# Removal of the unused bf16 `blank` tile from the GpSimd constant setup, with the constant count adjusted

A Trainium2 kernel in raw Bass, reviewed for correctness before it was run.

## The reference

~~~python
import numpy as np
import jax
import jax.numpy as jnp
def _softmax(x, axis=-1):
    return jax.nn.softmax(x, axis=axis)
def _gelu(x):
    return jax.nn.gelu(x, approximate=True)
def _silu(x):
    return jax.nn.silu(x)
def _sigmoid(x):
    return jax.nn.sigmoid(x)
def _layernorm(x, axis=-1, eps=1e-05):
    m = jnp.mean(x, axis=axis, keepdims=True)
    v = jnp.var(x, axis=axis, keepdims=True)
    return (x - m) / jnp.sqrt(v + eps)
def _scatter_add(tgt, idx, src, axis=0):
    return tgt.at[idx].add(src)
def _segment_sum(src, seg, n):
    return jax.ops.segment_sum(src, seg, n)
kernel_name = 'mk_metaformer_d1_conv_nchw512_r4_27f5c6'
def setup_inputs(seed: int=0):
    np.random.seed(seed)
    _w = jnp.asarray
    def _rec_inputs():
        import jax
        import jax.numpy as jnp
        _gk = jax.random.key(seed)
        x = 1.648e-05 + 1 * jax.random.normal(jax.random.fold_in(_gk, 1), (8, 128, 48, 48), jnp.float32)
        return x
    x = _rec_inputs()
    def _L0_conv_setup():
        import jax, jax.numpy as jnp
        import numpy as np
        HEADS = 8
        EMBED = 128
        def _feature(t):
            return jax.nn.elu(t) + 1.0
        def _to_multihead(t, heads):
            n, c, h, w = t.shape
            t = t.reshape(n, heads, c // heads, h * w)
            return jnp.transpose(t, (0, 1, 3, 2))
        def _linear_causal_numerator(Q, K, V):
            n, heads, L, dk = Q.shape
            dv = V.shape[-1]
            Qs = jnp.moveaxis(Q, 2, 0)
            Ks = jnp.moveaxis(K, 2, 0)
            Vs = jnp.moveaxis(V, 2, 0)
            S0 = jnp.zeros((n, heads, dk, dv), Q.dtype)
            def step(S, qkv):
                q, k, v = qkv
                S = S + k[..., :, None] * v[..., None, :]
                o = jnp.einsum('nhk,nhkv->nhv', q, S)
                return (S, o)
            _, outs = jax.lax.scan(step, S0, (Qs, Ks, Vs))
            return jnp.moveaxis(outs, 0, 2)
        key = jax.random.key(seed)
        k0, k1, k2 = jax.random.split(key, 3)
        x = jax.random.normal(k0, (8, 128, 48, 48), dtype=jnp.float32)
        scale = 1.0 / np.sqrt(512.0)
        Wq = jax.random.normal(k1, (128, 128), dtype=jnp.float32) * scale
        bq = jnp.zeros((128,), dtype=jnp.float32)
        Wkv = jax.random.normal(k2, (256, 128), dtype=jnp.float32) * scale
        bkv = jnp.zeros((256,), dtype=jnp.float32)
        return {'x': x, 'Wq': Wq, 'bq': bq, 'Wkv': Wkv, 'bkv': bkv}
    _L0_conv_all = _L0_conv_setup()
    _L0_conv_in = {k: v for k, v in _L0_conv_all.items() if k in ('Wq', 'bq', 'Wkv', 'bkv')}
    del _L0_conv_all
    def _L0_ffn_setup():
        import jax, jax.numpy as jnp
        import numpy as np
        B, C, IN_LEN, OUT_LEN, E, TOP_K, N_I = (1, 2048, 128, 128, 8, 2, 16)
        key = jax.random.key(seed)
        ks = jax.random.split(key, 8)
        w = lambda k, shape, sc=0.02: jax.random.normal(k, shape, dtype=jnp.float32) * sc
        return {'x': jax.random.normal(ks[0], (B, C, IN_LEN), dtype=jnp.float32), 'Ins_tk': jax.random.normal(ks[1], (B, N_I, OUT_LEN), dtype=jnp.float32), 'gate_w': w(ks[2], (IN_LEN, E)), 'expert_w': w(ks[3], (E, IN_LEN, OUT_LEN)), 'expert_b': jnp.zeros((E, OUT_LEN), dtype=jnp.float32), 'gamma_w': w(ks[4], (E, OUT_LEN)), 'beta_w': w(ks[5], (E, OUT_LEN, OUT_LEN)), 'rmod_w': w(ks[6], (OUT_LEN, E))}
    _L0_ffn_all = _L0_ffn_setup()
    _L0_ffn_in = {k: v for k, v in _L0_ffn_all.items() if k in ('Ins_tk', 'gate_w', 'expert_w', 'expert_b', 'gamma_w', 'beta_w', 'rmod_w')}
    del _L0_ffn_all
    return {'x': x, 'L0_conv_Wq': _L0_conv_in['Wq'], 'L0_conv_bq': _L0_conv_in['bq'], 'L0_conv_Wkv': _L0_conv_in['Wkv'], 'L0_conv_bkv': _L0_conv_in['bkv'], 'L0_ffn_Ins_tk': _L0_ffn_in['Ins_tk'], 'L0_ffn_gate_w': _L0_ffn_in['gate_w'], 'L0_ffn_expert_w': _L0_ffn_in['expert_w'], 'L0_ffn_expert_b': _L0_ffn_in['expert_b'], 'L0_ffn_gamma_w': _L0_ffn_in['gamma_w'], 'L0_ffn_beta_w': _L0_ffn_in['beta_w'], 'L0_ffn_rmod_w': _L0_ffn_in['rmod_w']}
def reference(x, L0_conv_Wq, L0_conv_bq, L0_conv_Wkv, L0_conv_bkv, L0_ffn_Ins_tk, L0_ffn_gate_w, L0_ffn_expert_w, L0_ffn_expert_b, L0_ffn_gamma_w, L0_ffn_beta_w, L0_ffn_rmod_w):
    import jax
    import jax.numpy as jnp
    def _L0_conv_ref(x, Wq, bq, Wkv, bkv):
        import jax, jax.numpy as jnp
        import numpy as np
        HEADS = 8
        EMBED = 128
        def _feature(t):
            return jax.nn.elu(t) + 1.0
        def _to_multihead(t, heads):
            n, c, h, w = t.shape
            t = t.reshape(n, heads, c // heads, h * w)
            return jnp.transpose(t, (0, 1, 3, 2))
        def _linear_causal_numerator(Q, K, V):
            n, heads, L, dk = Q.shape
            dv = V.shape[-1]
            Qs = jnp.moveaxis(Q, 2, 0)
            Ks = jnp.moveaxis(K, 2, 0)
            Vs = jnp.moveaxis(V, 2, 0)
            S0 = jnp.zeros((n, heads, dk, dv), Q.dtype)
            def step(S, qkv):
                q, k, v = qkv
                S = S + k[..., :, None] * v[..., None, :]
                o = jnp.einsum('nhk,nhkv->nhv', q, S)
                return (S, o)
            _, outs = jax.lax.scan(step, S0, (Qs, Ks, Vs))
            return jnp.moveaxis(outs, 0, 2)
        n, _, h, w = x.shape
        q = jnp.einsum('nchw,oc->nohw', x, Wq) + bq[None, :, None, None]
        kv = jnp.einsum('nchw,oc->nohw', x, Wkv) + bkv[None, :, None, None]
        K_, V_ = (kv[:, :EMBED], kv[:, EMBED:])
        Q = _feature(_to_multihead(q, HEADS))
        K = _feature(_to_multihead(K_, HEADS))
        V = _to_multihead(V_, HEADS)
        den = 1.0 / (jnp.einsum('nhld,nhld->nhl', Q, jnp.cumsum(K, axis=1)) + 1e-10)
        num = _linear_causal_numerator(Q, K, V)
        out = num * den[..., None]
        out = jnp.transpose(out, (0, 1, 3, 2)).reshape(n, -1, h, w)
        return out
    def _L0_ffn_ref(x, Ins_tk, gate_w, expert_w, expert_b, gamma_w, beta_w, rmod_w):
        import jax, jax.numpy as jnp
        import numpy as np
        B, C, IN_LEN, OUT_LEN, E, TOP_K, N_I = (1, 2048, 128, 128, 8, 2, 16)
        Bx, Cx, L = x.shape
        xf = x.reshape(-1, L)
        ins = Ins_tk[0]
        router_gamma = jnp.mean(ins @ rmod_w, axis=0)
        logits = xf @ gate_w + router_gamma
        probs = jax.nn.softmax(logits.astype(jnp.float32), axis=-1)
        rw, sel = jax.lax.top_k(probs, TOP_K)
        combine = jnp.sum(jax.nn.one_hot(sel, E, dtype=rw.dtype) * rw[..., None], axis=1)
        gam = jnp.mean(ins @ gamma_w.T, axis=0)
        bet = jnp.einsum('nh,ehd->ed', ins, beta_w) / N_I
        eo = jnp.einsum('nl,eld->end', xf, expert_w) + expert_b[:, None, :]
        mod = gam[:, None, None] * eo + bet[:, None, :]
        out = jnp.einsum('ne,end->nd', combine, mod)
        return out.reshape(Bx, Cx, OUT_LEN)
    def _gn(v, G=32, eps=1e-05):
        B_, C_, H_, W_ = v.shape
        g = v.reshape(B_, G, C_ // G, H_, W_)
        m = jnp.mean(g, axis=(2, 3, 4), keepdims=True)
        s = jnp.var(g, axis=(2, 3, 4), keepdims=True)
        return ((g - m) / jnp.sqrt(s + eps)).reshape(v.shape)
    def _ln_c(v, eps=1e-06):
        m = jnp.mean(v, axis=1, keepdims=True)
        s = jnp.var(v, axis=1, keepdims=True)
        return (v - m) / jnp.sqrt(s + eps)
    def _ln_t(v, eps=1e-05):
        m = jnp.mean(v, axis=-1, keepdims=True)
        s = jnp.var(v, axis=-1, keepdims=True)
        return (v - m) / jnp.sqrt(s + eps)
    def _to_tokens(v):
        B_, C_, H_, W_ = v.shape
        return v.reshape(B_, C_, H_ * W_).transpose(0, 2, 1)
    def _from_tokens(t, like):
        B_, C_, H_, W_ = like.shape
        return t.transpose(0, 2, 1).reshape(B_, C_, H_, W_)
    x = x + _L0_conv_ref(_ln_c(x), L0_conv_Wq, L0_conv_bq, L0_conv_Wkv, L0_conv_bkv)
    t = _to_tokens(x)
    t = t + _L0_ffn_ref(_ln_t(t), L0_ffn_Ins_tk, L0_ffn_gate_w, L0_ffn_expert_w, L0_ffn_expert_b, L0_ffn_gamma_w, L0_ffn_beta_w, L0_ffn_rmod_w)
    x = _from_tokens(t, x)
    return x
_drawn_inputs = setup_inputs
def setup_inputs(seed=0):
    import zlib
    import numpy as np
    out = dict(_drawn_inputs(seed))
    spreads = {'L0_conv_bq': (0.0, 0.8), 'L0_conv_bkv': (0.0, 0.1), 'L0_ffn_expert_b': (0.0, 2.0)}
    factors = {'L0_ffn_Ins_tk': 8.0,
     'L0_ffn_gate_w': 8.0,
     'L0_ffn_expert_w': 8.0,
     'L0_ffn_gamma_w': 8.0,
     'L0_ffn_beta_w': 8.0,
     'L0_ffn_rmod_w': 8.0}
    for name, (base, spread) in spreads.items():
        noise = np.random.default_rng([zlib.crc32(name.encode()), seed]).standard_normal(out[name].shape)
        drawn = base * np.exp(spread * noise) if base else spread * noise
        out[name] = jnp.asarray(drawn.astype(out[name].dtype))
    for name, factor in factors.items():
        out[name] = (out[name] * factor).astype(out[name].dtype)
    return out
~~~

## The kernel before

This version passed the check below.

Parts that the change does not touch are left out, as marked.

~~~python
from contextlib import ExitStack
import concourse.bass as bass
from concourse import mybir
F32 = mybir.dt.float32
F32R = mybir.dt.float32r
ALU = mybir.AluOpType
ACT = mybir.ActivationFunctionType
AX = mybir.AxisListType.X
IMAGES, CH, TOKENS = 8, 128, 48 * 48
HEADS, HD = 8, 16
EXPERTS, INSTR = 8, 16
T = 128
SUB = 64
U = 4
CHUNKS = TOKENS // T
PAR = IMAGES // U
GROUPS = PAR * CHUNKS
PAIRS = HEADS // 2
PAIR = 2 * HD
WIDE = T + EXPERTS
IN_G = 3
ROWS = 32
BIG = 1.0e30
ROOT = CH ** -0.5
FIRST_WEIGHTS, REST_WEIGHTS = 5, 7
CONSTS = 19
FIRST_DVE = 4 + 5 + 4
REST_DVE = 9 + 8 + 1 + 3
class Group:
    def __init__(self, half, par, edge):
        self.half, self.par, self.edge, self.i = half, par, edge, half * PAR + par
def program(nc, x_d, wq_d, bq_d, wkv_d, bkv_d, ins_d, gate_d, ew_d, eb_d, gamma_d, beta_d, rmod_d, out_d):
    ctx = ExitStack()
    with ctx:
        def sb(name, shape, dtype=F32):
            return ctx.enter_context(nc.sbuf_tensor(name, shape, dtype))
        def ps(name, banks):
            return ctx.enter_context(nc.psum_tensor(name, [128, 512 * banks], F32))
        def sem(name):
            return ctx.enter_context(nc.semaphore(name))
        ident = sb("ident", [128, 128])
        tri = sb("tri", [128, T])
        tri64 = sb("tri64", [128, SUB])
        heads_mask = sb("heads_mask", [128, 128])
        mask32 = sb("mask32", [128, PAIR])
        parity = sb("parity", [128, 2])
        order = sb("order", [128, U, EXPERTS])
        centre = sb("centre", [128, 128])
        mean_ins = sb("mean_ins", [INSTR, 128])
        minus_half = sb("minus_half", [128, U])
        eps = sb("eps", [128, 2, U])
        place = sb("place", [EXPERTS, 2, 128])
        blank = sb("blank", [128, 32], mybir.dt.bfloat16)
        sel_rows = sb("sel_rows", [128, 2])
        sel = sb("sel", [128, 2, 128], F32R)
        w_raw = sb("w_raw", [128, 3, 128])
        w_t = sb("w_t", [128, 384])
        w_qkv = sb("w_qkv", [128, 384])
        w_high = sb("w_high", [128, 384], F32R)
        w_low = sb("w_low", [128, 384], F32R)
        b_qkv = sb("b_qkv", [128, 384])
        gate_raw = sb("gate_raw", [128, EXPERTS])
        cent_gate = sb("cent_gate", [128, WIDE])
        rmod = sb("rmod", [128, EXPERTS])
        router_b = sb("router_b", [128, EXPERTS])
        ins = sb("ins", [INSTR, 128])
        ins_mean = sb("ins_mean", [128, 128])
        gamma_raw = sb("gamma_raw", [EXPERTS, 128])
        gamma_t = sb("gamma_t", [128, EXPERTS])
        gamma_all = sb("gamma_all", [128, EXPERTS])
        gamma_col = sb("gamma_col", [EXPERTS, 1])
        beta_raw = sb("beta_raw", [128, EXPERTS, 128])
        beta_t = sb("beta_t", [128, EXPERTS])
        e_bias_raw = sb("e_bias_raw", [EXPERTS, 128])
        e_bias = sb("e_bias", [EXPERTS, 128])
        eb_high = sb("eb_high", [128, 128], F32R)
        eb_low = sb("eb_low", [128, 128])
        eb_rows = sb("eb_rows", [128, 128], F32R)
        e_raw = sb("e_raw", [128, EXPERTS, 128])
        e_w = sb("e_w", [128, EXPERTS, 128])
        pause = sb("pause", [128, 1])
        x = sb("x", [128, PAR, U, T])
        x_res = sb("x_res", [128, PAR, U, T])
        x_high = sb("x_high", [128, PAR, U, T], F32R)
        x_low = sb("x_low", [128, PAR, U, T], F32R)
        bn = sb("bn", [128, U, 6])
        mv1 = sb("mv1", [128, PAR, U, 2])
        ve1 = sb("ve1", [128, U])
        rstd1 = sb("rstd1", [128, PAR, U])
        qkv = sb("qkv", [128, PAR, U, 384])
        ex = sb("ex", [128, U, 256])
        feat = sb("feat", [128, PAR, U, 256])
        k_sum = sb("k_sum", [128, U, HEADS, HD])
        qk = sb("qk", [128, U, 128])
        den = sb("den", [128, U, HEADS])
        den1 = sb("den1", [128, U, HEADS])
        rden = sb("rden", [128, U, HEADS])
        qn = sb("qn", [128, U, 128])
        v_pad = sb("v_pad", [128, PAR, U, HEADS, PAIR])
        k_t = sb("k_t", [128, PAR, U, T])
        q_t = sb("q_t", [128, PAR, U, T])
        q_eo = sb("q_eo", [128, PAR, U, 2, T])
        probs = sb("probs", [128, PAR, PAIRS, U, 2, SUB])
        kv_new = sb("kv_new", [128, 2, U, PAIR])
        state = sb("state", [128, IMAGES, PAIR])
        middle = sb("middle", [128, PAR, U, PAIR])
        x1 = sb("x1", [128, PAR, U, T])
        squares = sb("squares", [128, U, 128])
        ss = sb("ss", [128, PAR, U])
        ve2 = sb("ve2", [128, U])
        rstd2 = sb("rstd2", [128, PAR, U])
        lg_raw = sb("lg_raw", [128, U, EXPERTS])
        lg0 = sb("lg0", [128, U, EXPERTS])
        lg = sb("lg", [128, U, EXPERTS])
        lgm = sb("lgm", [128, U, EXPERTS])
        lg2 = sb("lg2", [128, U, EXPERTS])
        top = sb("top", [128, 4, U])
        rank = sb("rank", [128, U, EXPERTS])
        equal = sb("equal", [128, U, EXPERTS])
        rank2 = sb("rank2", [128, U, EXPERTS])
        hot = sb("hot", [128, 3, U, EXPERTS])
        pexp = sb("pexp", [128, U, EXPERTS])
        picked = sb("picked", [128, U, EXPERTS])
        psum_ = sb("psum_", [128, 2, U])
        weight = sb("weight", [128, U, 2, EXPERTS])
        coef4 = sb("coef4", [128, U, 4, 2, 2 * EXPERTS], F32R)
        coef_t = sb("coef_t", [128, PAR, U * T], F32R)
        spread = sb("spread", [128, 2, 512])
        xs = sb("xs", [128, PAR, EXPERTS, U * T])
        o = sb("o", [128, PAR, U, T])
        wide_a, wide_b = ps("wide_a", 2), ps("wide_b", 2)
        bank_g, bank_o = ps("bank_g", 1), ps("bank_o", 1)
        num = ps("num", 2)
        w_bank = [wide_a[:, 0:512], wide_a[:, 512:1024], wide_b[:, 0:512], wide_b[:, 512:1024]]
        names = ("consts setup first_loaded rest_loaded first_pe first_dve rest_pe rest_dve "
                 "xt_done proj0 proj1 proj2 proj3 kt_done qt_done scores_done kv_done inter_done values_done "
                 "x1c_done ct_done bias_done spread0 spread1 out_done "
                 "bn_done stats_done qkv0 qkv1 qkv2 qkv3 feat0 feat1 den_sum den_eps rden_done prob0 prob1 kv_masked "
                 "x1_done product logits maximum under ranks rank_max largest others others_max equal_done ranks2 "
                 "rank2_max second both_done picked_done exp_sum exp_inv coef_done scale_done "
                 "scaled0 scaled1 scaled2 scaled3 o_done "
                 "x_high_done ex0 ex1 v_even v_odd k_first k_evac q_evac q_even q_odd squares_done lg_done pexp_done "
                 "coef_high ct_evac spread_evac spread_evac0 "
                 "x_low_done ve1_done rstd1_done cumsum qk_done qn_done middle_done state_done ve2_done rstd2_done "
                 "coef_low turn").split()
        S = {n: sem(n) for n in names}
        x_loaded = [sem(f"x_loaded{b}") for b in range(PAR)]
        r_loaded = [sem(f"r_loaded{b}") for b in range(PAR)]
        stored = [sem(f"stored{b}") for b in range(PAR)]
        def dram(d, g):
            return d[U * g.par:U * g.par + U, :, bass.ds(g.half * T, T)].rearrange("n p t -> p n t")
        def need(eng, name, count):
            if isinstance(count, int):
                count = min(count, GROUPS)
            if not isinstance(count, int) or count > 0:
                eng.wait_ge(S[name], count)
        def flat(v):
            return v.rearrange("p u t -> p (u t)")
        def steps(eng, step, depth):
            def at_edge(k):
                def at(age):
                    n = k - age
                    return Group(n // PAR, n % PAR, True) if 0 <= n < GROUPS else None
                return at
            def at_loop(t, j):
                def at(age):
                    return Group(t + (j - age) // PAR, (j - age) % PAR, False)
                return at
            first = (depth + 4) // PAR
            for k in range(first * PAR):
                step(at_edge(k))
            with eng.Fori(first, CHUNKS) as t:
                for j in range(PAR):
                    step(at_loop(t, j))
            for k in range(GROUPS, GROUPS + depth):
                step(at_edge(k))
        block = ctx.enter_context(nc.Block())
        @block.sync
        def _(sp):
            def load_x(g):
                need(sp, "xt_done", g.i - 1)
                need(sp, "x_low_done", g.i - 1)
                sp.dma_start(x[:, g.par], dram(x_d, g)).then_inc(x_loaded[g.par], 16)
            def load_later(g):
                if not g.edge or g.half > 0:
                    load_x(g)
            def load_residual(g):
                need(sp, "x1_done", g.i - 1)
                sp.dma_start(x_res[:, g.par], dram(x_d, g)).then_inc(r_loaded[g.par], 16)
            def store(g):
                need(sp, "o_done", g.i + 1)
                sp.dma_start(dram(out_d, g), o[:, g.par]).then_inc(stored[g.par], 16)
            for b in range(PAR):
                load_x(Group(0, b, True))
                if b == 0:
                    weights = [
                        (w_raw[:, 0], wq_d), (w_raw[:, 1], wkv_d[0:128]), (w_raw[:, 2], wkv_d[128:256]),
                        (b_qkv[:, 0:128], bq_d.partition_broadcast(128)),
                        (b_qkv[:, 128:384], bkv_d.partition_broadcast(128)),
                        (gate_raw[:], gate_d), (rmod[:], rmod_d), (ins[:], ins_d[0]), (gamma_raw[:], gamma_d),
                        (e_bias_raw[:], eb_d), (beta_raw[:], beta_d.rearrange("e h d -> h e d")),
                        (e_raw[:], ew_d.rearrange("e l d -> l e d")),
                    ]
                    assert len(weights) == FIRST_WEIGHTS + REST_WEIGHTS
                    for n, (dst, src) in enumerate(weights):
                        sp.dma_start(dst, src).then_inc(S["first_loaded" if n < FIRST_WEIGHTS else "rest_loaded"], 16)
            def step(at):
                g = at(0)
                if g:
                    load_later(g)
                g = at(7)
                if g:
                    store(g)
                g = at(3)
                if g:
                    load_residual(g)
            steps(sp, step, 7)
            for b in range(PAR):
                sp.wait_ge(stored[b], 16 * CHUNKS)
        @block.gpsimd
        def _(pool):
            tt = nc.gpsimd.tensor_tensor
            def made(instruction):
                instruction.then_inc(S["consts"], 1)
            def select(out, width, base, step=-1):
                return nc.gpsimd.affine_select(out=out, in_=out, compare_op=ALU.not_equal, fill=1.0, base=base,
                                               pattern=[[step, width]], channel_multiplier=1)
            for n, (t, v) in enumerate(((ident, 0.0), (tri, 1.0), (heads_mask, 1.0), (place, 0.0), (sel_rows, 0.0))):
                nc.gpsimd.memset(t[:], v).then_inc(S["setup"], 1)
            pool.wait_ge(S["setup"], 5)
            made(select(ident[:], 128, 0))
            made(nc.gpsimd.affine_select(out=tri[:], in_=tri[:], compare_op=ALU.is_ge, fill=0.0, base=0,
                                         pattern=[[1, T]], channel_multiplier=-1))
            blocks = heads_mask[:].rearrange("p (h d) -> p h d", d=HD)
            nc.gpsimd.affine_select(out=blocks, in_=blocks, compare_op=ALU.is_ge, fill=0.0, base=0,
                                    pattern=[[-HD, HEADS], [0, HD]], channel_multiplier=1).then_inc(S["setup"], 1)
            pool.wait_ge(S["setup"], 6)
            made(nc.gpsimd.affine_select(out=blocks, in_=blocks, compare_op=ALU.is_ge, fill=0.0, base=HD - 1,
                                         pattern=[[HD, HEADS], [0, HD]], channel_multiplier=-1))
            for e in range(EXPERTS):
                made(nc.gpsimd.memset(order[:, :, e:e + 1], float(EXPERTS - e)))
            made(nc.gpsimd.memset(mean_ins[:], 1.0 / INSTR))
            made(nc.gpsimd.memset(minus_half[:], -0.5))
            made(nc.gpsimd.memset(eps[:, 0], 1e-6))
            made(nc.gpsimd.memset(eps[:, 1], 1e-5))
            made(nc.gpsimd.memset(v_pad[:, 0], 0.0))
            made(nc.gpsimd.memset(v_pad[:, 1], 0.0))
            made(nc.gpsimd.memset(state[:], 0.0))
            done = 6
            for k in range(2):
                for r in range(4):
                    for part in range(2):
                        row = ROWS * r + r + 4 * k + 2 * EXPERTS * part
                        select(sel_rows[:, k:k + 1], 1, -row, 0).then_inc(S["setup"], 1)
                        done += 1
                        pool.wait_ge(S["setup"], done)
            for n, first in ((0, EXPERTS), (0, 3 * EXPERTS), (1, ROWS + EXPERTS)):
                select(place[:, n], 128, first).then_inc(S["setup"], 1)
                done += 1
                pool.wait_ge(S["setup"], done)
            made(nc.gpsimd.memset(blank[:], 0.0))
            pool.wait_ge(S["consts"], CONSTS)
            def x_low_part(g):
                need(pool, "x_high_done", g.i + 1)
                need(pool, "proj3", g.i - 1)
                tt(x_low[:, g.par], x[:, g.par], x_high[:, g.par].bitcast(F32), ALU.subtract)\
                    .then_inc(S["x_low_done"], 1)
            def deviation1(g):
                need(pool, "rstd1_done", g.i)
                need(pool, "stats_done", g.i + 1)
                need(pool, "qkv3", g.i - 1)
                tt(ve1[:], mv1[:, g.par, :, 1], eps[:, 0], ALU.add).then_inc(S["ve1_done"], 1)
                need(pool, "ve1_done", g.i + 1)
                tt(rstd1[:, g.par], ve1[:], minus_half[:], ALU.pow).then_inc(S["rstd1_done"], 1)
            def cumulative_keys(g):
                need(pool, "qk_done", g.i)
                f = feat[:, g.par].rearrange("p u (s h d) -> p u s h d", s=2, d=HD)
                need(pool, "feat0", g.i + 1)
                need(pool, "feat1", g.i + 1)
                tt(k_sum[:, :, 1], f[:, :, 1, 0], f[:, :, 1, 1], ALU.add).then_inc(S["cumsum"], 1)
                for h in range(2, HEADS):
                    pool.wait_ge(S["cumsum"], (HEADS - 1) * g.i + h - 1)
                    tt(k_sum[:, :, h], k_sum[:, :, h - 1], f[:, :, 1, h], ALU.add).then_inc(S["cumsum"], 1)
            def query_keys(g):
                pool.wait_ge(S["cumsum"], (HEADS - 1) * (g.i + 1))
                need(pool, "k_first", g.i + 1)
                need(pool, "den_sum", g.i)
                tt(qk[:], k_sum[:].rearrange("p u h d -> p u (h d)"), feat[:, g.par, :, 0:128], ALU.mult)\
                    .then_inc(S["qk_done"], 1)
            def normalised_queries(g):
                need(pool, "rden_done", g.i + 1)
                need(pool, "qt_done", g.i)
                tt(qn[:].rearrange("p u (h d) -> p u h d", d=HD),
                   feat[:, g.par, :, 0:128].rearrange("p u (h d) -> p u h d", d=HD),
                   rden[:].unsqueeze(3).broadcast_to([128, U, HEADS, HD]), ALU.mult).then_inc(S["qn_done"], 1)
            def middle_state(g):
                need(pool, "kv_masked", g.i + 1)
                need(pool, "inter_done", g.i - 1)
                need(pool, "state_done", g.i - 1)
                tt(middle[:, g.par], state[:, U * g.par:U * g.par + U], kv_new[:, 0], ALU.add)\
                    .then_inc(S["middle_done"], 1)
            def next_state(g):
                need(pool, "middle_done", g.i + 1)
                need(pool, "inter_done", g.i + 1)
                tt(state[:, U * g.par:U * g.par + U], middle[:, g.par], kv_new[:, 1], ALU.add)\
                    .then_inc(S["state_done"], 1)
            def deviation2(g):
                need(pool, "rstd2_done", g.i)
                need(pool, "squares_done", g.i + 1)
                need(pool, "scale_done", g.i - 1)
                tt(ve2[:], ss[:, g.par], eps[:, 1], ALU.add).then_inc(S["ve2_done"], 1)
                need(pool, "ve2_done", g.i + 1)
                tt(rstd2[:, g.par], ve2[:], minus_half[:], ALU.pow).then_inc(S["rstd2_done"], 1)
            def coef_low_part(g):
                need(pool, "coef_high", g.i + 1)
                need(pool, "ct_done", g.i)
                tt(coef4[:, :, :, 1], weight[:].rearrange("p u s e -> p u (s e)").unsqueeze(2)
                   .broadcast_to([128, U, 4, 2 * EXPERTS]), coef4[:, :, :, 0].bitcast(F32), ALU.subtract)\
                    .then_inc(S["coef_low"], 1)
            def scale_pair(g, pair, evac, done):
                need(pool, evac, g.i + 1)
                need(pool, "x1_done", g.i + 1)
                need(pool, "out_done", g.i - 1)
                tt(xs[:, g.par, 2 * pair:2 * pair + 2], spread[:], flat(x1[:, g.par]).unsqueeze(1)
                   .broadcast_to([128, 2, U * T]), ALU.mult).then_inc(S[done], 1)
            def step(at):
                g = at(5)
                if g:
                    scale_pair(g, 3, "spread_evac", "scaled3")
                g = at(0)
                if g:
                    x_low_part(g)
                g = at(4)
                if g:
                    deviation2(g)
                g = at(2)
                if g:
                    cumulative_keys(g)
                g = at(3)
                if g:
                    middle_state(g)
                g = at(4)
                if g:
                    coef_low_part(g)
                g = at(2)
                if g:
                    query_keys(g)
                g = at(0)
                if g:
                    deviation1(g)
                g = at(3)
                if g:
                    next_state(g)
                g = at(2)
                if g:
                    normalised_queries(g)
            pool.wait_ge(S["consts"], CONSTS)
            steps(pool, step, 5)
        @block.scalar
        def _(act):
            copy = ACT.Copy
            def x_high_part(g):
                act.wait_ge(x_loaded[g.par], 16 * (g.half + 1))
                need(act, "proj3", g.i - 1)
                need(act, "x_low_done", g.i - 1)
                nc.scalar.activation(x_high[:, g.par], x[:, g.par], copy).then_inc(S["x_high_done"], 1)
            def exponentials(g, h):
                need(act, f"qkv{2 * h}", g.i + 1)
                need(act, f"qkv{2 * h + 1}", g.i + 1)
                need(act, f"feat{h}", g.i)
                nc.scalar.activation(ex[:, 2 * h:2 * h + 2], qkv[:, g.par, 2 * h:2 * h + 2, 0:256], ACT.Exp,
                                     bias=-1.0).then_inc(S[f"ex{h}"], 1)
            def padded_values(g, e, done):
                for u in range(U):
                    need(act, f"qkv{u}", g.i + 1)
                need(act, "values_done", g.i - 1)
                v = qkv[:, g.par, :, 256:384].rearrange("p u (g e d) -> p u g e d", e=2, d=HD)[:, :, :, e]
                nc.scalar.activation(v_pad[:, g.par, :, e::2, HD * e:HD * e + HD], v, copy).then_inc(S[done], 1)
            def first_keys(g):
                need(act, "feat0", g.i + 1)
                need(act, "feat1", g.i + 1)
                need(act, "qk_done", g.i)
                nc.scalar.activation(k_sum[:, :, 0], feat[:, g.par, :, 128:128 + HD], copy).then_inc(S["k_first"], 1)
            def keys(g):
                need(act, "kt_done", g.i + 1)
                need(act, "scores_done", g.i - 1)
                nc.scalar.activation(flat(k_t[:, g.par]), bank_g[:], copy).then_inc(S["k_evac"], 1)
            def queries(g):
                need(act, "qt_done", g.i + 1)
                need(act, "inter_done", g.i - 1)
                nc.scalar.activation(flat(q_t[:, g.par]), bank_g[:], copy).then_inc(S["q_evac"], 1)
            def masked_queries(g, e, done):
                need(act, "qt_done", g.i + 1)
                need(act, "scores_done", g.i - 1)
                nc.scalar.activation(q_eo[:, g.par, :, e], bank_g[:].rearrange("p (u t) -> p u t", t=T), copy,
                                     scale=parity[:, e:e + 1]).then_inc(S[done], 1)
            def sum_squares(g):
                need(act, "squares_done", g.i)
                need(act, "x1c_done", g.i + 1)
                need(act, "ve2_done", g.i - 1)
                for u in range(U):
                    src = bank_g[:, WIDE * u:WIDE * u + T] if u < IN_G else w_bank[3][:, 0:T]
                    last = nc.scalar.activation(squares[:, u], src, ACT.Square, scale=ROOT,
                                                accum_out=ss[:, g.par, u:u + 1])
                last.then_inc(S["squares_done"], 1)
            def raw_logits(g):
                need(act, "x1c_done", g.i + 1)
                need(act, "product", g.i)
                wide = bank_g[:, 0:WIDE * IN_G].rearrange("p (u t) -> p u t", t=WIDE)
                nc.scalar.activation(lg_raw[:, 0:IN_G], wide[:, :, T:WIDE], copy)
                nc.scalar.activation(lg_raw[:, IN_G], w_bank[3][:, T:WIDE], copy).then_inc(S["lg_done"], 1)
            def router_exp(g):
                need(act, "under", g.i + 1)
                need(act, "picked_done", g.i)
                need(act, "exp_sum", g.i)
                nc.scalar.activation(pexp[:], lgm[:], ACT.Exp).then_inc(S["pexp_done"], 1)
            def coef_high_part(g):
                need(act, "scale_done", g.i + 1)
                need(act, "coef_low", g.i)
                need(act, "ct_done", g.i)
                nc.scalar.activation(coef4[:, :, :, 0], weight[:].rearrange("p u s e -> p u (s e)").unsqueeze(2)
                                     .broadcast_to([128, U, 4, 2 * EXPERTS]), copy).then_inc(S["coef_high"], 1)
            def coefs(g):
                need(act, "ct_done", g.i + 1)
                need(act, "spread1", g.i - 1)
                need(act, "bias_done", g.i - 1)
                nc.scalar.activation(coef_t[:, g.par], bank_g[:], copy).then_inc(S["ct_evac"], 1)
            def spread_pair(g, bank, scaled, done):
                need(act, "spread1", g.i + 1)
                need(act, scaled, g.i)
                nc.scalar.activation(spread[:].rearrange("p n t -> p (n t)"), bank[:], copy).then_inc(S[done], 1)
            def step(at):
                g = at(3)
                if g:
                    exponentials(g, 1)
                g = at(5)
                if g:
                    sum_squares(g)
                    raw_logits(g)
                g = at(3)
                if g:
                    padded_values(g, 0, "v_even")
                g = at(4)
                if g:
                    masked_queries(g, 0, "q_even")
                    masked_queries(g, 1, "q_odd")
                g = at(5)
                if g:
                    router_exp(g)
                g = at(4)
                if g:
                    queries(g)
                g = at(3)
                if g:
                    first_keys(g)
                g = at(0)
                if g:
                    x_high_part(g)
                g = at(2)
                if g:
                    exponentials(g, 0)
# ... lines 462 to 467 left out
                if g:
                    keys(g)
                    padded_values(g, 1, "v_odd")
            act.wait_ge(S["consts"], CONSTS)
            act.wait_ge(S["first_dve"], FIRST_DVE)
            steps(act, step, 5)
        @block.vector
        def _(dve):
# ... lines 476 to 499 left out
            def rest_of_weights():
                done = [0]
                def make(instruction):
                    instruction.then_inc(S["rest_dve"], 1)
                    done[0] += 1
                dve.wait_ge(S["consts"], CONSTS)
                dve.wait_ge(S["rest_loaded"], 16 * REST_WEIGHTS)
                dve.wait_ge(S["rest_pe"], 1)
# ... lines 508 to 750 left out
        def _(pe):
# ... lines 752 to 761 left out
            def rest_of_weights():
                pe.wait_ge(S["consts"], CONSTS)
                pe.wait_ge(S["rest_loaded"], 16 * REST_WEIGHTS)
                transpose(num[:, 0:EXPERTS], gamma_raw[:], ident[0:EXPERTS, 0:EXPERTS])
# ... lines 766 to 1065 left out
_NAMES = ["x", "L0_conv_Wq", "L0_conv_bq", "L0_conv_Wkv", "L0_conv_bkv", "L0_ffn_Ins_tk", "L0_ffn_gate_w",
          "L0_ffn_expert_w", "L0_ffn_expert_b", "L0_ffn_gamma_w", "L0_ffn_beta_w", "L0_ffn_rmod_w"]
def kernel(**inputs):
# ... lines 1069 to 1073 left out
    for name in _NAMES:
# ... lines 1075 to 1078 left out
        args.append(nc.dram_tensor("in_" + name, a.shape, mybir.dt.from_np(a.dtype), kind="ExternalInput").ap())
    out = nc.dram_tensor("out", (IMAGES, CH, TOKENS), F32, kind="ExternalOutput").ap()
# ... lines 1081 to 1084 left out
~~~

## The change

The change removes `blank`, a small zeroed bf16 tile that no shown engine code reads, together with the GpSimd memset that filled it. `CONSTS` drops from 19 to 18 so that every engine waiting for the constants still waits for exactly the number of increments GpSimd issues. The setup gets one instruction shorter, a little SBUF is freed, and the arithmetic is left alone.

~~~diff
--- before.py
+++ after.py
@@ -22,9 +22,9 @@
 ROWS = 32
 BIG = 1.0e30
 ROOT = CH ** -0.5
 FIRST_WEIGHTS, REST_WEIGHTS = 5, 7
-CONSTS = 19
+CONSTS = 18
 FIRST_DVE = 4 + 5 + 4
 REST_DVE = 9 + 8 + 1 + 3
 class Group:
     def __init__(self, half, par, edge):
@@ -49,9 +49,8 @@
         mean_ins = sb("mean_ins", [INSTR, 128])
         minus_half = sb("minus_half", [128, U])
         eps = sb("eps", [128, 2, U])
         place = sb("place", [EXPERTS, 2, 128])
-        blank = sb("blank", [128, 32], mybir.dt.bfloat16)
         sel_rows = sb("sel_rows", [128, 2])
         sel = sb("sel", [128, 2, 128], F32R)
         w_raw = sb("w_raw", [128, 3, 128])
         w_t = sb("w_t", [128, 384])
@@ -257,9 +256,8 @@
             for n, first in ((0, EXPERTS), (0, 3 * EXPERTS), (1, ROWS + EXPERTS)):
                 select(place[:, n], 128, first).then_inc(S["setup"], 1)
                 done += 1
                 pool.wait_ge(S["setup"], done)
-            made(nc.gpsimd.memset(blank[:], 0.0))
             pool.wait_ge(S["consts"], CONSTS)
             def x_low_part(g):
                 need(pool, "x_high_done", g.i + 1)
                 need(pool, "proj3", g.i - 1)
~~~

## The check

The check is the build for the chip, then a run in the instruction-level simulator with its race detector on. The run must end, and the outputs must be finite and agree with the reference within bounds. The ways it can end:

A. it passes
B. a data race: two accesses to the same memory (SBUF, PSUM or DRAM) that nothing orders, a PSUM bank conflict among them
C. a semaphore race: a wait that different increments can meet, or an increment or clear that is not ordered with a wait and can change what the wait sees
D. deadlock or hang: instructions wait on each other for ever, whether the build finds the cycle, the simulator stops, or the run times out
E. NaN or inf turns up in an output or on the way
F. wrong values: finite, but they differ from the reference by more than the check allows
G. a read of memory that was never written or still holds another tile's data, or an access out of bounds
H. the build refuses the kernel: no space, an operand or instruction that the hardware rules do not allow, or a check of the builder such as low-precision accumulation
I. the chip stops the program with an error

## The review, before the run

**Counts.** The remaining `made(...)` calls are:
- `ident`, `tri` and the second `heads_mask` select: 3
- eight `order` columns: 11
- `mean_ins`: 12
- `minus_half`: 13
- two `eps` rows: 15
- two `v_pad` halves: 17
- `state`: 18

`CONSTS = 18` is therefore reachable. GpSimd, ScalarE, VectorE and TensorE all use the symbol in their shown waits, so no count deadlock follows.

**Names and space.** No shown line reads `blank`. A leftover use in the omitted code would be a NameError at build, which is unlikely. Later tiles move by 64 bytes per partition, which keeps 4-byte alignment and frees space.

**What count 18 now means.** GpSimd builds `sel_rows` and `place` after the `state` memset. These selects increment `setup`, not `consts`. There are 16 on `sel_rows` (2 × 4 × 2) and 3 on `place`, so `done` runs from 6 to 25, with `pool.wait_ge(S["setup"], done)` after each one.

In the old code `made(nc.gpsimd.memset(blank[:], 0.0))` came after the wait for `setup` 25. The nineteenth `consts` increment could not occur before all 19 selects had finished. `consts >= 19` thus published `place` and `sel_rows` to the other engines, although `blank` itself carried no data.

In the new code the eighteenth increment comes from `state`, before the first of those 19 selects. `consts >= 18` says nothing about them. The later `pool.wait_ge(S["consts"], CONSTS)` orders only GpSimd itself.

**Readers.** `place` and `sel_rows` are raw material for the rest of the weights: `place` for the expert-bias rows, `sel_rows` for `sel`. The heads of both `rest_of_weights` functions are shown. TensorE waits `consts >= CONSTS` and `rest_loaded >= 16 * REST_WEIGHTS`. VectorE adds `rest_pe >= 1`. The DMA count is independent of GpSimd, and `rest_pe` comes from TensorE, which stands behind the same weak waits. No shown wait on another engine names `setup`.

**What could still order them.** GpSimd issues `x_low_part` of group 0 only after the `setup` 25 wait. An engine that has waited for `x_low_done >= 1` is therefore ordered after the selects. If TensorE calls `rest_of_weights` only after its first projection, the race is closed transitively, and VectorE inherits the order through `rest_pe`. The first/rest split makes such interleaving plausible, but the call sites are omitted. The explicit `consts` waits at the head of both functions read as the intended publication. A wait on `setup` in omitted code would also close the race.

**If it is open.** The race detector would see GpSimd's `affine_select` writes to `place` or `sel_rows` unordered with TensorE or VectorE reads. Slow weight DMAs might make the values right in practice, but the accesses would still be unordered. Both tiles are memset first under `setup`, so NaN is less likely than a partly built selector.

**Checked and safe.**
- ScalarE starts earlier, but the `v_pad` zeros it depends on are among the 18.
- `state`, `eps` and `minus_half` are also among the 18, and GpSimd's own wait covers them.
- `sel_rows` and `place` selects remain serialised against each other by `setup`.
- The `x_low`, `state`, `middle` and `coef4` handshakes are unchanged.
- PSUM use, shapes, dtypes and numerics are unchanged.

The least trusted place is the gap between the last `place` select and `pool.wait_ge(S["consts"], CONSTS)`: nothing there now tells another engine that `place` and `sel_rows` are complete.

Chances: A 0.41, B 0.51, C 0.01, D 0.01, E 0.01, F 0.02, G 0.01, H 0.02, I 0.00.

Forecast: B

## The result

The version failed with a data race.

~~~text
RaceCondition: Single-core race (core 0)
READ(sel_rows) without proper synchronization with prior op WRITE(sel_rows) which is Pool instruction #37, but this READ is only synchronized with Pool instructions through #29.
Prior Instruction I-263 :  PL TensorScalarAffineSelect out=[dt.float32@sel_rows_set:[[2, 128], [1, 1]]] in=[R[Pool_val_1065353216_264], dt.float32@sel_rows_set:[[2, 128], [1, 1]]] base=-115 pattern=[[0, 1]] channel_multiplier=1 compare_op=AluOpType.not_equal fill_value=nan  update:S[setup]++1
Current Instruction I-1594 : DVE TensorCopy out=[dt.float32r@sel_set:[[256, 128], [1, 256]]] in=[dt.float32@sel_rows_set:[[2, 128], [1, 2], [0, 128]]]  update:S[rest_dve]++1
~~~

## The repair

A later version passed the same check. Against the failing version:

~~~diff
--- before.py
+++ after.py
@@ -17,19 +17,19 @@
 GROUPS = PAR * CHUNKS
 PAIRS = HEADS // 2
 PAIR = 2 * HD
 WIDE = T + EXPERTS
 IN_G = 3
 ROWS = 32
 BIG = 1.0e30
 ROOT = CH ** -0.5
 FIRST_WEIGHTS, REST_WEIGHTS = 5, 7
-CONSTS = 18
+CONSTS = 19
 FIRST_DVE = 4 + 5 + 4
 REST_DVE = 9 + 8 + 1 + 3
 class Group:
     def __init__(self, half, par, edge):
         self.half, self.par, self.edge, self.i = half, par, edge, half * PAR + par
 def program(nc, x_d, wq_d, bq_d, wkv_d, bkv_d, ins_d, gate_d, ew_d, eb_d, gamma_d, beta_d, rmod_d, out_d):
     ctx = ExitStack()
     with ctx:
         def sb(name, shape, dtype=F32):
@@ -251,18 +251,19 @@
                     for part in range(2):
                         row = ROWS * r + r + 4 * k + 2 * EXPERTS * part
                         select(sel_rows[:, k:k + 1], 1, -row, 0).then_inc(S["setup"], 1)
                         done += 1
                         pool.wait_ge(S["setup"], done)
             for n, first in ((0, EXPERTS), (0, 3 * EXPERTS), (1, ROWS + EXPERTS)):
                 select(place[:, n], 128, first).then_inc(S["setup"], 1)
                 done += 1
                 pool.wait_ge(S["setup"], done)
+            made(nc.gpsimd.memset(squares[:], 0.0))
             pool.wait_ge(S["consts"], CONSTS)
             def x_low_part(g):
                 need(pool, "x_high_done", g.i + 1)
                 need(pool, "proj3", g.i - 1)
                 tt(x_low[:, g.par], x[:, g.par], x_high[:, g.par].bitcast(F32), ALU.subtract)\
                     .then_inc(S["x_low_done"], 1)
             def deviation1(g):
                 need(pool, "rstd1_done", g.i)
                 need(pool, "stats_done", g.i + 1)
~~~

## Which parts matter

Each of these was run through the same check:

- only the part of the repair at lines 26 to 26 (from `CONSTS = 18`) of the failing version: deadlocked ("DeadlockException: Deadlock detected! / simulate(): machine quiescent with 5 timeline(s) still parked — deadlock: /   core 0 I-1584: parked on SemWait { wait: SyncWait { sync_type: semaphore, id: 100, ant_name: Some("consts"), wait_mode: sem_ge_imm, wait_value: Some(19), wait_reg: None }, receive_overhead_ns: 11 }")
- only the part of the repair at lines 260 to 260 (from `pool.wait_ge(S["consts"], CONSTS)`) of the failing version: failed with a data race, as before

## Why

The deleted line `made(nc.gpsimd.memset(blank[:], 0.0))` filled a tile that no printed code reads. Its increment of `consts`, however, was the only one placed after the selects that finish `sel_rows` and `place`.

**Before the change.** Pool issues 16 selects on `sel_rows` and 3 on `place`. Each increments `setup` and is followed by `pool.wait_ge(S["setup"], done)`, with `done` running from 7 to 25. The `blank` memset stood behind the last of these waits and gave the nineteenth `consts` increment. Any engine that passed `consts >= 19` was therefore ordered after all 19 selects.

**After it.** The 18 remaining `made(...)` calls end with `made(nc.gpsimd.memset(state[:], 0.0))`, which precedes the select loop. `CONSTS = 18` matches the count, so the waits on `consts` do not hang. But `consts >= 18` can be met while none of the 19 selects has run.

**The message.** The reader is a VectorE copy from `sel_rows` into `sel` that increments `rest_dve`. VectorE's `rest_of_weights` begins with waits on `consts`, `rest_loaded` and `rest_pe`.

The named write has `base=-115`. With `row = ROWS * r + r + 4 * k + 2 * EXPERTS * part`, k = 0, r = 3, part = 1 gives 96 + 3 + 0 + 16 = 115. That is the eighth select, the last on column 0. The tool calls it Pool instruction #37 and says the read is synchronized only through #29, eight instructions earlier. Eight instructions before the eighth select, not counting waits, is the `state` memset. So the reader's knowledge of Pool stops at the eighteenth increment. The waits on `rest_loaded` and `rest_pe` carried it no further.

**The repair.** It has two parts, and both are needed:
- `made(nc.gpsimd.memset(squares[:], 0.0))` puts a `consts` increment behind the `setup` 25 wait again. Alone it failed with a data race, as before, because a wait for 18 is still met at `state`.
- `CONSTS = 19` makes the waiters demand that increment. Alone it deadlocked. All 18 increments lie in Pool's code before its own `pool.wait_ge(S["consts"], CONSTS)`, and no `made` follows it. Pool and every other engine waiting for `consts >= 19` then wait for an increment that nobody issues. The printed parked wait is on `consts` with value 19.

Together they cure the race rather than silence it: the increment cannot be issued until Pool has seen all 19 selects complete.

The choice of `squares` is not what cures it. In the version that passed first, the memset went to `blank`, and it ordered the reads equally well. In the printed code `sum_squares` writes all 128 columns of `squares[:, u]` for every u, so nothing printed needs those zeros. Without an extra memset, moving `made(nc.gpsimd.memset(state[:], 0.0))` behind both select loops, after the `setup` 25 wait, and keeping `CONSTS = 18` should order the reads too (not run).

**Not settled.** The run stopped at one race, so whether the readers of `place` race as well is not shown, though its selects come later still. Why the tool named the column 0 write rather than one on column 1 is not shown. Nor are the absolute Pool numbers: counting from the first memset makes `state` the 24th, not #29. Only the difference of eight is accounted for. The deadlocked run reports five parked timelines and prints one.

## On a chip

It could do harm on a chip: VectorE could copy `sel_rows` while some ones are still missing and build a wrong `sel`, giving wrong numbers with no error. This rests on the code and on the Trainium skill's page "Trainium Architecture — The Big Picture", which says that engines run independently and that unsynchronized access to the same memory is a real hazard. Whether the seven weight transfers awaited through `rest_loaded` would usually hide it is shown by nothing here.

## The review in hindsight

The review was right, in letter and in cause. The deciding step was not to stop when the 18 `made(...)` calls matched `CONSTS = 18`, but to ask where the eighteenth increment sits: "In the new code the eighteenth increment comes from `state`, before the first of those 19 selects." From there it found that `consts >= 18` "says nothing about them" and named `sel_rows`, `place` and the two `rest_of_weights` functions as the exposed reads.

It also named two paths that could have closed the race: a VectorE wait inheriting a later Pool order through `rest_pe`, if TensorE had first projected group 0, and a wait on `setup` in omitted code. The call sites are left out, so leaving 0.41 on a pass was fair. The message settles it: the reader was synchronized only through #29, so neither path ordered this read.

The review did not say which of the two tiles or engines would be caught first. The run shows VectorE and `sel_rows`. No real flaw stands in the argument.

## What to carry to other kernels

Before deleting an instruction whose data nobody reads, look at the semaphore it increments and at what it stands behind: its increment may be the only one that publishes earlier work. A wait count that equals the number of increments shows that the wait can be met once all of them are issued, but does not show that the wait covers the right writes. Find the last increment a wait needs in the producer's order, and list every write that comes after it and is read elsewhere. When such an increment is restored, restore the wait value with it: here one without the other either deadlocked or raced.
